# A change to a kernel

A Trainium2 kernel in raw Bass. Each change is traced through the code before it is run; then its result is given, and at the end why.

## The inputs

From the reference program:

~~~python
kernel_name = 'mk_metaformer_d4_conv_nhwc768_r4_90e6b5'
~~~

The reference program's inputs, by name, type and shape:

~~~text
x: float32 [1, 16, 16, 192]
L0_conv_wq: float32 [12, 16, 192]
L0_conv_bq: float32 [12, 16]
L0_conv_wk: float32 [12, 16, 192]
L0_conv_bk: float32 [12, 16]
L0_conv_wv: float32 [12, 16, 192]
L0_conv_bv: float32 [12, 16]
L0_conv_rel_pos_h: float32 [31, 16]
L0_conv_rel_pos_w: float32 [31, 16]
L0_conv_proj_w: float32 [192, 192]
L0_conv_proj_b: float32 [192]
L0_ffn_Wg: float32 [192, 8]
L0_ffn_W1: float32 [8, 192, 768]
L0_ffn_b1: float32 [8, 768]
L0_ffn_W2: float32 [8, 768, 192]
L0_ffn_b2: float32 [8, 192]
L1_conv_qkv_w: float32 [192, 576]
L1_conv_qkv_b: float32 [576]
L1_conv_proj_w: float32 [192, 192]
L1_conv_proj_b: float32 [192]
L1_conv_rel_pos_h: float32 [63, 16]
L1_conv_rel_pos_w: float32 [63, 16]
L1_ffn_Wr: float32 [192, 8]
L1_ffn_br: float32 [8]
L1_ffn_Wfc: float32 [8, 192, 768]
L1_ffn_bfc: float32 [8, 768]
L1_ffn_Wproj: float32 [8, 768, 192]
L1_ffn_bproj: float32 [8, 192]
L2_conv_qkv_w: float32 [192, 576]
L2_conv_qkv_b: float32 [576]
L2_conv_proj_w: float32 [192, 192]
L2_conv_proj_b: float32 [192]
L2_conv_rel_pos_h: float32 [63, 16]
L2_conv_rel_pos_w: float32 [63, 16]
L2_ffn_ln1_w: float32 [192]
L2_ffn_ln2_w: float32 [192]
L2_ffn_c_attn_w: float32 [576, 192]
L2_ffn_c_proj_w: float32 [192, 192]
L2_ffn_w_g: float32 [8, 192]
L2_ffn_c_fc: float32 [8, 192, 768]
L2_ffn_c_proj_e: float32 [8, 768, 192]
L3_conv_gate_w: float32 [8, 192]
L3_conv_w1: float32 [8, 768, 192]
L3_conv_b1: float32 [8, 768]
L3_conv_w2: float32 [8, 192, 768]
L3_conv_b2: float32 [8, 192]
L3_conv_ws1: float32 [768, 192]
L3_conv_bs1: float32 [768]
L3_conv_ws2: float32 [192, 768]
L3_conv_bs2: float32 [192]
L3_ffn_Wg_s: float32 [1, 192, 384]
L3_ffn_Wu_s: float32 [1, 192, 384]
L3_ffn_Wd_s: float32 [1, 384, 192]
L3_ffn_Wg_r: float32 [8, 192, 384]
L3_ffn_Wu_r: float32 [8, 192, 384]
L3_ffn_Wd_r: float32 [8, 384, 192]
L3_ffn_W_router: float32 [192, 8]
L3_ffn_expert_bias: float32 [8]
~~~

## The kernel

This version passes the check below. Parts that the changes do not touch are left out, as marked.

~~~python
from contextlib import ExitStack
import concourse.bass as bass
# ... lines 3 to 8 stand in the diff
AX = mybir.AxisListType
P = 128
SIDE = 16
T = SIDE * SIDE
TT = T // P
C = 192
KC = 2
CH = C // KC
CR = C - P
NH = 12
HD = C // NH
SLOT = 64
PAIRS = NH // 2
GROUPS = NH // 4
REL = 2 * SIDE - 1
RELS = 2 * REL
RELW = RELS * NH
RELH = RELW // KC
E = 8
# ... lines 28 to 32 left out
CONST = {}
_at = 0
for _name, _n in (("ident", P), ("earlier", P), ("ones", P), ("iota", E), ("onehot", TT * 2 * SIDE), ("rowhot", TT * SIDE), ("places", 64),
                  ("causal", P)):
    CONST[_name] = slice(_at, _at + _n)
    _at += _n
CONST_W = _at
ATTN = (dict(rel=True, eps=1e-6), dict(rel=True, eps=1e-6), dict(rel=True, eps=1e-6), dict(rel=False, eps=1e-5))
MOE = (
    dict(n=8, act="relu", b=True, rbias=False, over_all=True, cap=False, eps=1e-5),
    dict(n=8, act="gelu_tanh", b=True, rbias=True, over_all=False, cap=False, eps=1e-5),
    dict(n=8, act="gelu", b=False, rbias=False, over_all=False, cap=True, eps=1e-5),
    dict(n=9, act="gelu", b=True, rbias=False, over_all=False, cap=False, eps=1e-6),
    dict(n=9, act="glu", b=False, rbias=True, over_all=False, cap=False, eps=1e-5),
)
CHUNKS = 2 * HB
ROWS = (P, CR + 1)
SLOTS = 3 * T
EARLY = SLOTS - 2 * T
USED = SLOTS - 32
GROUP_KINDS = (("static",) * 2 + ("dynamic",) * 4, ("static",) * 2 + ("dynamic",) * 4, ("static",) * 4,
               ("shared",) * 2 + ("static",) * 2 + ("dynamic",) * 4, ("shared",) * 2 + ("static",) * 2 + ("dynamic",) * 4)
GROUP0 = [sum(len(kinds) for kinds in GROUP_KINDS[:m]) for m in range(6)]
SHARED = [kinds.count("shared") for kinds in GROUP_KINDS]
ROUTED = [len(kinds) - SHARED[m] for m, kinds in enumerate(GROUP_KINDS)]
ROUTED0 = [sum(ROUTED[:m]) for m in range(6)]
DYN0 = [sum(kinds.count("dynamic") for kinds in GROUP_KINDS[:m]) for m in range(6)]
OPEN = (0, 1, None, 2, 3)
BIAS = (0, 1, None, 2, None)
# ... lines 62 to 67 stand in the diff
LN_OF = {(kind, n): TT * (k + (2 if k >= BLOCKS.index(("attn", 3)) else 1)) for k, (kind, n) in enumerate(BLOCKS)}
def metaformer_kernel(nc, a, out):
    ctx = ExitStack()
    with ctx:
        def sb(name, shape, dt=F32):
            return ctx.enter_context(nc.sbuf_tensor(name, shape, dt))
        def sem(name):
            return ctx.enter_context(nc.semaphore(name))
        x = sb("x", [P, TT, C])
        tln = sb("tln", [P, TT, C])
        stats = {eps: sb(f"stats_{name}", [P, TT, 9]) for name, eps in (("a", 1e-6), ("b", 1e-5))}
        moments = sb("moments", [P, TT, 2])
        minus_half = sb("minus_half", [P, TT])
        rstd = sb("rstd", [P, TT])
        xn = sb("xn", [P, TT, C + 1])
        xT = sb("xT", [P, KC, T])
        consts = sb("consts", [P, CONST_W])
        ident = consts[:, CONST["ident"]]
# ... lines 86 to 122 left out
        disp = sb("disp", [P, TT, USED], F32R)
        xn_hi, xn_lo = sb("xn_hi", [P, TT, 2 * P], F32R), sb("xn_lo", [P, TT, 2 * P], F32R)
        hplace = sb("hplace", [P, 768])
        hT = sb("hT", [P, CHUNKS * P])
        yplace = sb("yplace", [P, C])
        ylast = sb("ylast", [P, C])
        combT = sb("combT", [P, 2, T])
        wr = sb("wr", [P, 5, KC, E])
        rbias = sb("rbias", [P, 2, TT, E])
        b1T = sb("b1T", [9 * CHUNKS, 3, P])
        lnw = sb("lnw", [CH, 2, KC])
        lnm = sb("lnm", [P, KC])
        later = sb("later", [P, SLOTS - EARLY])
        many = sb("many", [E, E])
        block_id = sb("block_id", [1, 16])
# ... lines 138 to 148 stand in the diff
        rden = sb("rden", [P, TT])
        place = sb("place", [P, TT, E])
        spot = sb("spot", [P, TT, E])
        spots = sb("spots", [P, 2, TT, E])
        spot1 = sb("spot1", [P, 2, TT])
        spot2 = sb("spot2", [P, TT])
        g2 = sb("g2", [P, TT])
        g21 = sb("g21", [P, TT])
        over = sb("over", [E, E])
        blocks = sb("blocks", [E, 1])
        begun = sb("begun", [1, 16, E])
        owner = sb("owner", [1, 16], U32)
        gates = sb("gates", [P, TT, E + 1])
        scratch = nc.dram_tensor("rel_scratch", [3, T, RELW], F32, kind="Internal").ap()
        b1_rows = nc.dram_tensor("b1_rows", [3, 9 * CHUNKS, P], F32, kind="Internal").ap()
        bank = [ctx.enter_context(nc.psum_tensor(f"bank{i}", [P, 512], F32)) for i in range(8)]
        B_QT0, B_QK, B_REL, B_V = (0, 2), (1, 2), (3, 4, 5, 6), (7, 5, 5, 5)
        B_KT, B_QT_FIRST, B_QT_SECOND, B_QT_REST = (0, 1, 2), 3, (0, 1), 4
# ... lines 167 to 173 stand in the diff
        mw_in = [sem(f"moe_small_in{i}") for i in range(5)]
        w1_in = [sem(f"expert_pair_w1_in{p}") for p in range(4)]
        w2_in = [sem(f"expert_pair_w2_in{p}") for p in range(4)]
        b1_in, b1_out, b1_row_in, lnm_in = sem("b1_in"), sem("b1_rows_out"), sem("b1_rows_in"), sem("lnm_in")
        sh_w1_in, sh_w2_in = sem("shared_w1_in"), sem("shared_w2_in")
        rel_out = [sem(f"rel_to_dram{t}") for t in range(TT)]
        rel_in = [sem(f"rel_from_dram{t}") for t in range(TT)]
        y_out = sem("result_out")
        dve_own, minus_half_ready = sem("dve_own"), sem("minus_half_ready")
        pool_ready, warm_ready = sem("pool_constants_ready"), sem("warm_up_operand_ready")
        kst_ready = sem("k_onehots_ready")
        var_ready, rstd_ready, xn_ready = sem("var_ready"), sem("rstd_ready"), sem("xn_ready")
        xT_psum, xT_act, xT_dve = sem("xT_psum"), sem("xT_act"), sem("xT_dve")
        qTs_psum, qTs_ready = sem("qTs_psum"), sem("qTs_ready")
        qk_psum, k_ready = sem("qk_psum"), sem("k_ready")
        rel_psum, rel_dve, rel_act = sem("rel_psum"), sem("rel_copied_dve"), sem("rel_copied_act")
        q_ready, q_rel_ready, q_clear = sem("q_ready"), sem("q_rel_ready"), sem("q_rel_cleared")
        q_rel_pool = sem("q_rel_ready_pool")
        kw_psum, kw_act, kw_dve = sem("keys_w_psum"), sem("keys_w_act"), sem("keys_w_dve")
        v_psum, v_ready = sem("v_psum"), sem("v_ready")
        kT_psum, kT_dve, kT_act = sem("kT_psum"), sem("kT_dve"), sem("kT_act")
        qT_psum, qT_dve, qT_act = sem("qT_psum"), sem("qT_dve"), sem("qT_act")
        s_psum, nmax_ready, exp_ready = sem("scores_psum"), sem("nmax_ready"), sem("exp_ready")
        rinv_ready, rwide_ready, scale_psum = sem("rinv_ready"), sem("rinv_widened"), sem("o_scales_psum")
        scale_ready = sem("o_scales_copied")
        pT_psum, pT_dve, pT_act = sem("pT_psum"), sem("pT_dve"), sem("pT_act")
        o_psum, o_ready = sem("o_psum"), sem("o_ready")
        proj_psum = sem("proj_psum")
        tables_ready, pad_ready, thirds_ready = sem("slot_tables_ready"), sem("weight_rows_cleared"), sem("lnm_cleared")
# ... lines 203 to 208 stand in the diff
        disp_ready, disp2_ready = sem("static_dispatch_ready"), sem("dynamic_dispatch_ready")
        part2_ready, comb1_ready = sem("dynamic_gate_parts_ready"), sem("dynamic_combine_half_ready")
        comb_ready, comb2_ready = sem("static_combine_ready"), sem("dynamic_combine_ready")
        xd_psum, xd_act, xd_dve = sem("static_tokens_psum"), sem("static_tokens_act"), sem("static_tokens_dve")
        xd2_psum, xd2_act, xd2_dve = sem("dynamic_tokens_psum"), sem("dynamic_tokens_act"), sem("dynamic_tokens_dve")
        w1c_act, w1c_pool, w1c_dve = sem("block_w1_copied_act"), sem("block_w1_copied_pool"), sem("block_w1_copied_dve")
        w2c_act, w2c_pool, w2c_dve = sem("block_w2_copied_act"), sem("block_w2_copied_pool"), sem("block_w2_copied_dve")
        hp_psum, hp_ready = sem("hidden_psum"), sem("hidden_ready")
        silu_ready, glu_ready = sem("silu_ready"), sem("glu_ready")
        hT_psum, hT_act, hT_dve = sem("hiddenT_psum"), sem("hiddenT_act"), sem("hiddenT_dve")
        combT_psum, combT_ready = sem("combT_psum"), sem("combT_ready")
        yp_psum, yp_ready, sum_psum = sem("group_out_psum"), sem("group_out_ready"), sem("sum_psum")
        sh_psum, acc_done = sem("shared_out_psum"), sem("result_ready")
        def ln_bank(t, rows):
            return bank[B_LN[t]][0:rows, 0:KC * P].rearrange("p (k n) -> p k n", k=KC)
# ... lines 224 to 269 left out
        def _(sp):
# ... lines 271 to 315 left out
            def load_small(m):
# ... lines 317 to 322 left out
                if MOE[m]["rbias"]:
                    for t in range(TT):
                        sp.dma_start(rbias[:, m // 4, t], a[f"M{m}_rbias"].partition_broadcast(P)).then_inc(mw_in[m], 16)
# ... lines 326 to 328 left out
            sp.dma_start(ident, a["consts"][:, CONST["ident"]]).then_inc(ident_in, 16)
            sp.dma_start(wqkv[0:CH, 0], a["A0_wqkv"]).then_inc(wqkv0_in, 16)
            load_attn(0)
            sp.dma_start(consts[:, P:], a["consts"][:, P:]).then_inc(c_in, 16)
# ... lines 333 to 337 left out
            for kind, n in BLOCKS:
                if kind == "attn":
# ... lines 340 to 417 left out
        def _(pool):
# ... lines 419 to 434 left out
            for t in range(TT):
                at = CONST["onehot"].start + t * 2 * SIDE
                oh = consts[:, at:at + 2 * SIDE].unsqueeze(1).broadcast_to([P, NH, 2 * SIDE])
                pool.tensor_copy(k_st[:, t, :, HD:HD + 2 * SIDE], oh).then_inc(kst_ready, 1)
                at = CONST["rowhot"].start + t * SIDE
                oh = consts[:, at:at + SIDE].unsqueeze(1).broadcast_to([P, NH, SIDE])
                pool.tensor_copy(q_st[:, t, :, HD + SIDE:HD + 2 * SIDE], oh).then_inc(kst_ready, 1)
            def attn(n):
# ... lines 443 to 453 left out
                for p in range(PAIRS):
# ... lines 455 to 459 left out
                    for h in range(2):
                        pool.tensor_copy(wide[:, h], rinv[:, p % 2, h].unsqueeze(2).broadcast_to([P, TT, 32])).then_inc(rwide_ready, 1)
            def slot_tables():
                for at in range(0, SLOTS - EARLY, CAP):
                    pool.tensor_scalar(later[:, at:at + CAP], consts[:, CONST["places"]], float(32 + at), None, ALU.add)\
# ... lines 465 to 467 left out
                pool.tensor_scalar(many[:, :], consts[0:E, CONST["iota"]], 32.0, None, ALU.mult).then_inc(tables_ready, 1)
                for k in range(4):
                    pool.wait_ge(tables_ready, tables + 1 + k)
                    pool.tensor_scalar(block_id[:, 4 * k:4 * k + 4], consts[0:1, CONST["iota"]][:, 0:4], 4.0, float(k), ALU.mult, ALU.add)\
                        .then_inc(tables_ready, 1)
            def moe(m):
# ... lines 474 to 477 left out
                for first, end in ends:
                    at = min(first, P)
                    ins = pool.tensor_tensor(xn_lo[:, :, first:end], xn[:, :, at:at + end - first], xn_hi[:, :, first:end].bitcast(F32), ALU.subtract)
# ... lines 481 to 483 left out
                for t in range(TT):
                    pool.wait_ge(disp_ready, TT * m + t + 1)
                    pool.tensor_tensor(comb[:, t, 0:places].rearrange("p (e c) -> p e c", e=E),
                                       disp[:, t, 0:places].bitcast(F32).rearrange("p (e c) -> p e c", e=E),
                                       gates[:, t, 0:E].unsqueeze(2).broadcast_to([P, E, width(m)]), ALU.mult)\
# ... lines 489 to 492 left out
                if MOE[m]["b"]:
                    n = MOE[m]["n"]
                    pool.wait_ge(tail_ready, 2 * OPEN[m] + 1)
                    pool.tensor_copy(comb[:, :, USED:USED + n], gates[:, :, 0:n]).then_inc(tail_ready, 1)
                pool.wait_ge(owner_ready, OPEN[m] + 1)
                _, ids = nc.values_load_multi_w_load_instructions(owner[0:1, 4:8], engines=[mybir.EngineType.Pool], min_val=0, max_val=E - 1)
                n1, n2 = w1_width(m), a[f"M{m}_w2"].shape[2]
                def w1_copy(d):
                    if d:
                        pool.wait_ge(hp_psum, 2 * (GROUP0[m] + SHARED[m] + STATIC_GROUPS + d))
                    else:
                        for p in range(4):
                            pool.wait_ge(w1_in[p], 16 * W1_LOADS[m])
                        pool.wait_ge(b1_row_in, 16 * (OPEN[m] + 1 if MOE[m]["b"] else 3))
                    pool.tensor_copy(sw1[:, 1, 0:n1], rw1[:, bass.ds(ids[d], 1), 0:n1].rearrange("p a n -> p (a n)")).then_inc(w1c_pool, 1)
                def w2_copy(d):
                    if d:
                        pool.wait_ge(yp_psum, ROUTED0[m] + STATIC_GROUPS + d)
                    else:
                        for p in range(4):
                            pool.wait_ge(w2_in[p], 16 * (m + 1))
                    pool.tensor_copy(sw2[:, 1, 0:n2], rw2[:, bass.ds(ids[d], 1), 0:n2].rearrange("p a n -> p (a n)")).then_inc(w2c_pool, 1)
                w1_copy(0)
                pool.wait_ge(part2_ready, OPEN[m] + 1)
                for t in range(TT):
                    part = comb[:, t, EARLY:USED]
                    pool.tensor_scalar(part, later[:, 0:USED - EARLY], spot1[:, 0, t:t + 1], g21[:, t:t + 1], ALU.is_equal, ALU.mult)\
                        .then_inc(comb1_ready, 1)
                w2_copy(0)
                for d in range(1, 4):
                    w1_copy(d)
# ... lines 524 to 529 stand in the diff
            for kind, n in BLOCKS:
                if kind == "attn":
                    if n == 3:
                        ln(nln)
                        nln += 1
                    if n > 0:
                        ln(nln)
                        nln += 1
                    attn(n)
                else:
                    ln(nln)
                    nln += 1
                    moe(n)
        @block.scalar
        def _(act):
            def x_transposed(k, weight):
                kind, n = BLOCKS[k]
# ... lines 547 to 556 left out
                ins.then_inc(xT_act, 1)
            def attn(n):
# ... lines 559 to 590 left out
                def exps(p, *heads):
                    for h in heads or range(2):
                        act.wait_ge(nmax_ready, 2 * (n * PAIRS + p) + h + 1)
                        for t in range(TT):
                            act.activation(probs[:, p % 2, h, t, 0:keys_of(n, t)], scores_bank(p, h)[:, t, 0:keys_of(n, t)], ACT.Exp,
                                           bias=nmax[:, p % 2, h, t:t + 1],
# ... lines 597 to 621 left out
                scales(2)
                if n == 0:
                    act.wait_ge(b1T_ready, 2)
                    act.dma_start(b1_rows[:, 0:E * CHUNKS].rearrange("i r n -> r i n"), b1T[0:E * CHUNKS]).then_inc(b1_out, 16)
                    act.dma_start(b1_rows[2, E * CHUNKS:], b1T[E * CHUNKS:, 2]).then_inc(b1_out, 16)
            def moe(m):
                cfg = MOE[m]
                glu, sh = cfg["act"] == "glu", SHARED[m]
                n1, n2 = w1_width(m), a[f"M{m}_w2"].shape[2]
                act.wait_ge(xn_ready, LN_OF[("moe", m)])
                if split_rows(m):
                    act.activation(xn_hi[:, :, 0:C], xn[:, :, 0:C], ACT.Copy)
                    act.activation(xn_hi[:, :, C:], xn[:, :, P:C], ACT.Copy).then_inc(xn_hi_ready, 1)
                else:
                    act.activation(xn_hi[:, :, 0:C + 1], xn[:, :, :], ACT.Copy).then_inc(xn_hi_ready, 1)
                if m == 0:
# ... lines 638 to 646 stand in the diff
                        act.wait_ge(hp_psum, 2 * at + 1)
                        if g:
                            act.wait_ge(glu_ready, g)
                        act.activation(silu_g, bank[B_HP[at % 2][0]][:, 0:HB * P], ACT.Silu).then_inc(silu_ready, 1)
                        return
                    for b in range(2):
                        act.wait_ge(hp_psum, 2 * at + b + 1)
                        if at and b:
                            act.wait_ge(hT_psum, 2 * at)
                        act.activation(hplace[:, b * 384:(b + 1) * 384], bank[B_HP[at % 2][b]][:, 0:384], FUNC[cfg["act"]])\
                            .then_inc(hp_ready, 1)
                def turned(g):
                    at = GROUP0[m] + g
                    for b in range(2 if g < sh and not glu else 1):
                        act.wait_ge(hT_psum, 2 * at + b + 1 if not glu else 2 * GROUP0[4] + g + 1)
                        act.activation(hT[:, b * 384:(b + 1) * 384], bank[B_HT[b]][:, 0:384], ACT.Copy).then_inc(hT_act, 1)
                def w1_copy(d):
                    if d:
                        act.wait_ge(hp_psum, 2 * (GROUP0[m] + sh + STATIC_GROUPS + d))
                    else:
                        for p in range(4):
                            act.wait_ge(w1_in[p], 16 * W1_LOADS[m])
                        act.wait_ge(b1_row_in, 16 * (OPEN[m] + 1 if cfg["b"] else 3))
# ... lines 670 to 681 left out
                slots = 2 * T if cfg["cap"] else T
                if cfg["cap"]:
                    act.activation(xdT[:, 0, 0:slots], bank[B_XD[0]][:, 0:slots], ACT.Copy, scale=lnm[:, 0:1]).then_inc(xd_act, 1)
# ... lines 685 to 690 left out
                act.activation(xdT[:, 0, 0:slots], bank[B_XD[0]][:, 0:slots], ACT.Copy).then_inc(xd_act, 1)
# ... lines 692 to 696 left out
                act.wait_ge(owner_ready, OPEN[m] + 1)
# ... lines 698 to 700 left out
                act.wait_ge(xd2_psum, 2 * OPEN[m] + 1)
                act.activation(xdT[:, 0, EARLY:USED], bank[B_XD[0]][:, 0:USED - EARLY], ACT.Copy).then_inc(xd2_act, 1)
# ... lines 703 to 707 left out
                    if g + 1 < ROUTED[m]:
                        hidden(sh + g + 1)
                    if 3 <= g + 2 < ROUTED[m]:
                        w1_copy(g)
                    if 3 <= g + 1 < ROUTED[m]:
                        w2_copy(g - 1)
            for k, (kind, n) in enumerate(BLOCKS):
                x_transposed(k, LN_WEIGHT.get((kind, n)))
                if kind == "attn":
                    attn(n)
                else:
                    moe(n)
        @block.tensor
        def _(pe):
            def columns(of, m, t, c):
# ... lines 723 to 729 stand in the diff
                    pe.wait_ge(xn_ready, 2 * n + t + 1)
                    for c in range(KC):
                        at, rows = (c * P, (P, CR + 1)[c]) if moe_next else (c * CH, CH)
                        if BLOCKS[k] == ("moe", 4) and c:
                            pe.matmul(bank[B_LN[t]][CR:P, P:2 * P], xn[:, t, P:C], ident, start=True, stop=True)
# ... lines 735 to 741 stand in the diff
            def attn(n, k):
                if n == 0:
                    pe.wait_ge(wqkv0_in, 16)
                else:
                    pe.wait_ge(aw_in[n], 96 if ATTN[n]["rel"] else 32)
                pe.wait_ge(xT_act, k + 1)
                pe.wait_ge(xT_dve, k + 1)
                if ATTN[n]["rel"]:
                    for h in range(KC):
                        for c in range(KC):
                            ins = pe.matmul(bank[B_QT0[h]][0:CH, 0:T], wqkv[0:CH, n % 2, c, h * CH:(h + 1) * CH],
                                            xT[0:CH, c, :], start=(c == 0), stop=(c == KC - 1))
                        ins.then_inc(qTs_psum, 1)
                def values(*tiles):
                    for t in tiles:
# ... lines 757 to 831 left out
                stay_warm((0, 1, 1, 0)[n], B_S[0][0])
# ... lines 833 to 835 left out
                def scores(p):
# ... lines 837 to 861 left out
                scores(0)
                scores(1)
# ... lines 864 to 910 left out
                stay_warm(3, B_PT[0])
                probs_transposed(0)
                scores(2)
                scores(3)
                probs_transposed(1)
                scales(0)
                scores(4)
# ... lines 918 to 920 left out
                scores(5)
# ... lines 922 to 925 left out
                project(0)
                scales(2)
                values_summed(2)
                project(1)
                project(2)
            def moe(m, k):
                cfg = MOE[m]
                glu, sh, w = cfg["act"] == "glu", SHARED[m], width(m)
                chunks = HB if glu else CHUNKS
                tail = bank[B_TAIL]
                sums = bank[B_SUM]
                opened = []
                slots = 2 * T if cfg["cap"] else T
                def into_sum(t):
                    opened.append(t)
# ... lines 941 to 964 stand in the diff
                              start=True, stop=True).then_inc(begun_psum, 1)
                def static_tokens():
                    if sh:
                        pe.wait_ge(glu_ready if glu else hp_ready, 1 if glu else 2 * GROUP0[m] + 2)
                    pe.wait_ge(xn_hi_ready, m + 1)
                    for t in range(TT):
                        pe.wait_ge(disp_ready, TT * m + t + 1)
                        for c in range(KC):
                            for q, part in enumerate((xn_hi, xn_lo)):
                                if t == 0 and c == 0 and q == 1:
                                    pe.wait_ge(xn_lo_ready, m + 1)
                                ins = pe.matmul(bank[B_XD[c]][0:rows_of(m, c), 0:slots], columns(part, m, t, c), disp[:, t, 0:slots],
                                                start=(t == 0 and q == 0), stop=(t == TT - 1 and q == 1))
                            if t == TT - 1:
                                ins.then_inc(xd_psum, 1)
                def dynamic_tokens():
                    pe.wait_ge(glu_ready if glu else hp_ready, sh + 1 if glu else 2 * (GROUP0[m] + sh) + 2)
                    for t in range(TT):
                        pe.wait_ge(disp2_ready, TT * OPEN[m] + t + 1)
                        for c in range(KC):
                            for q, part in enumerate((xn_hi, xn_lo)):
                                ins = pe.matmul(bank[B_XD[c]][0:rows_of(m, c), 0:USED - EARLY], columns(part, m, t, c), disp[:, t, EARLY:],
# ... lines 987 to 989 left out
                def used(r, n):
                    return n - 1 if r == ROUTED[m] - 1 and not cfg["cap"] else n
                def up(g):
# ... lines 993 to 998 left out
                    elif kind == "static":
                        if r == 0:
                            pe.wait_ge(xd_act, m + 1)
                            if not cfg["cap"]:
                                pe.wait_ge(b1_row_in, 16 * (OPEN[m] + 1 if cfg["b"] else 3))
                        for p in range(r * n // 2, (r + 1) * n // 2):
                            pe.wait_ge(w1_in[p], 16 * W1_LOADS[m])
                    else:
                        d = DYN0[m] + r - STATIC_GROUPS
                        if r == STATIC_GROUPS:
                            pe.wait_ge(xd2_act, OPEN[m] + 1)
                            pe.wait_ge(xd2_dve, OPEN[m] + 1)
                        pe.wait_ge(w1c_act, d + 1)
                        pe.wait_ge(w1c_pool, d + 1)
                        pe.wait_ge(w1c_dve, 2 * (d + 1) - OPEN[m] - (r == ROUTED[m] - 1))
# ... lines 1014 to 1053 left out
                def down(g):
# ... lines 1055 to 1061 left out
                    else:
# ... lines 1063 to 1065 left out
                        pe.wait_ge(w2c_dve, 2 * (d + 1) - OPEN[m] - (r == ROUTED[m] - 1))
                    for c in range(chunks):
# ... lines 1068 to 1076 left out
                        for i in range(used(r, n)):
# ... lines 1078 to 1080 left out
                            else:
                                weights = rw2[:, r * n + i, c * C:(c + 1) * C] if kind == "static" else sw2[:, i, c * C:(c + 1) * C]
                                ins = pe.matmul(tail[i * w:(i + 1) * w, YP], hT[:, c * P + i * w:c * P + (i + 1) * w], weights,
# ... lines 1084 to 1089 left out
                def turn_combine(r):
                    if r == 0:
                        pe.wait_ge(comb_ready, TT * (m + 1))
                    if r == STATIC_GROUPS and not cfg["cap"]:
                        pe.wait_ge(comb2_ready, TT * (OPEN[m] + 1))
                        pe.wait_ge(tail_ready, 2 * OPEN[m] + (2 if cfg["b"] else 1))
                    for t in range(TT):
                        pe.transpose(bank[B_HT[t]][:, CT], comb[:, t, r * P:(r + 1) * P], ident).then_inc(combT_psum, 1)
                def add(r):
                    last = r == ROUTED[m] - 1
                    pe.wait_ge(yp_ready, ROUTED0[m] + r + 1)
                    if last and cfg["b"]:
                        pe.wait_ge(b2_in, 16 * (OPEN[m] + 1))
                    for t in range(TT):
                        tokens = combT[:, r % 2, t * P:(t + 1) * P]
                        if last:
                            pe.matmul(bank[B_LAST[t]][:, 0:C], tokens, (yplace if cfg["cap"] else ylast)[:, :], start=True, stop=True).then_inc(sum_psum, 1)
                        else:
                            ins = pe.matmul(sums[:, t * C:(t + 1) * C], tokens, yplace[:, :], start=into_sum(t), stop=(r == ROUTED[m] - 2),
                                            skip_group_check=True)
                    if r == ROUTED[m] - 2:
                        ins.then_inc(sum_psum, 1)
                router()
                if sh:
                    up(0)
                    positions()
                    up(1)
                    static_tokens()
                    first_blocks()
                    for g in range(sh):
                        turn(g)
# ... lines 1121 to 1129 stand in the diff
                    up(0)
                    up(1)
                turn_combine(0)
                if not cfg["cap"]:
                    dynamic_tokens()
                for r in range(ROUTED[m]):
                    if r and r + 1 < ROUTED[m]:
                        up(sh + r + 1)
                    turn(sh + r)
                    if r:
                        add(r - 1)
                    down(sh + r)
                add(ROUTED[m] - 1)
            pe.wait_ge(warm_ready, 1)
            nln = 0
            for k, (kind, n) in enumerate(BLOCKS):
                if (kind, n) == ("attn", 3):
# ... lines 1147 to 1149 left out
                (attn if kind == "attn" else moe)(n, k)
        @block.vector
        def _(dve):
            own = [0]
            def then(ins):
                own[0] += 1
                ins.then_inc(dve_own, 1)
            def settle():
                dve.wait_ge(dve_own, own[0])
            def ln(n, src, eps, dst=xn, src_at=None, first=0, ones_column=None):
                for t in range(first, TT):
                    if src_at is not None:
                        dve.wait_ge(dve_own, src_at[t])
                    then(dve.bn_stats(stats[eps][:, t, 0:6], src[:, t, :]))
                settle()
                for t in range(TT):
                    dve.bn_aggr(moments[:, t, :], stats[eps][:, t, :]).then_inc(var_ready, 1)
                if ones_column is not None:
                    then(dve.memset(xn[:, :, C:], ones_column))
                    settle()
# ... lines 1170 to 1173 left out
            def x_transposed(k, weight):
                kind, n = BLOCKS[k]
# ... lines 1176 to 1185 left out
                ins.then_inc(xT_dve, 1)
            def attn(n):
# ... lines 1188 to 1190 left out
                if ATTN[n]["rel"]:
                    dve.wait_ge(aw_in[n], 96 if n else 80)
                    then(dve.tensor_scalar(bq4, bqkv[:, 0:C], scale, None, ALU.mult))
                    for h in range(KC):
                        dve.wait_ge(qTs_psum, KC * n + h + 1)
                        dve.tensor_scalar(qTs[:, h, :], bank[B_QT0[h]][0:CH, 0:T], bq_col[:, n, h:h + 1], None, ALU.add)\
                            .then_inc(qTs_ready, 1)
                    settle()
                if n == 0:
                    dve.wait_ge(pool_ready, 5)
                def values():
                    dve.wait_ge(v_psum, TT * (n + 1))
                    for t in range(TT):
                        vp = bank[B_V[n]][:, t * C:(t + 1) * C].rearrange(heads, h=NH)
                        if ATTN[n]["rel"]:
                            ins = dve.tensor_tensor(v_st[:, t, :, 0:HD], vp, bqkv[:, 2 * C:3 * C].rearrange(heads, h=NH), ALU.add)
# ... lines 1207 to 1210 left out
                def key(t):
                    dve.wait_ge(qk_psum, TT * n + t + 1)
                    kp = bank[B_QK[t]][:, C:2 * C].rearrange(heads, h=NH)
                    if ATTN[n]["rel"]:
                        ins = dve.tensor_tensor(k_st[:, t, :, 0:HD], kp, bqkv[:, C:2 * C].rearrange(heads, h=NH), ALU.add)
# ... lines 1216 to 1218 left out
                def query(t):
                    qp = bank[B_QK[t]][:, 0:C].rearrange(heads, h=NH)
                    if ATTN[n]["rel"]:
                        ins = dve.scalar_tensor_tensor(q_st[:, t, :, 0:HD], qp, scale, bq4.rearrange(heads, h=NH),
                                                       ALU.mult, ALU.add)
# ... lines 1224 to 1226 left out
                def biased():
                    for t in range(TT if ATTN[n]["rel"] else 0):
                        then(dve.tensor_tensor(xb[:, t, :], src[:, t, :], bproj[:, :], ALU.add))
                def keysT(b):
                    dve.wait_ge(kT_psum, 3 * n + b + 1)
                    first = SLOT if n == 0 else 0
                    last = SLOT + HD + SIDE if n == 0 else P
                    dve.tensor_copy(kT[first:last, 2 * b:2 * b + 2, :], bank[B_KT[b]][first:last, :].rearrange("p (a t) -> p a t", a=2))\
# ... lines 1235 to 1270 left out
                def row_max(p, *heads):
                    for h in heads or range(2):
                        dve.wait_ge(s_psum, 2 * (n * PAIRS + p) + h + 1)
                        if n == 3:
                            mask = consts[:, CONST["causal"]].unsqueeze(1).broadcast_to([P, TT, P])
                            own_keys = bank[B_S[p % 2][h]][:, 0:TT * (T - P) + TT * P].rearrange("p (a k) -> p a k", k=P)[:, 0:4:3]
                            then(dve.tensor_tensor(own_keys, own_keys, mask, ALU.add))
                            settle()
# ... lines 1279 to 1322 left out
                scaled(1)
                turned(5)
                scaled(2)
                settle()
                at = []
                for t in range(TT):
                    dve.wait_ge(proj_psum, TT * n + t + 1)
                    then(dve.tensor_tensor((tln if n == 3 else x)[:, t], bank[B_PROJ[t]][:, 0:C], (tln if n == 3 else xb)[:, t], ALU.add))
                    at.append(own[0])
                return at
            def moe(m):
                cfg = MOE[m]
                glu, sh, w, cap = cfg["act"] == "glu", SHARED[m], width(m), cfg["cap"]
                n1, n2 = w1_width(m), a[f"M{m}_w2"].shape[2]
                iota = consts[:, CONST["iota"]]
# ... lines 1338 to 1368 stand in the diff
                                              1.0, sel[:, :, :], ALU.add, ALU.mult))
                settle()
                for t in range(TT):
                    dve.tensor_tensor(disp[:, t, 0:w * E].rearrange("p (e c) -> p e c", e=E),
                                      consts[:, CONST["places"]][:, 0:w].unsqueeze(1).broadcast_to([P, E, w]),
                                      place[:, t, :].unsqueeze(2).broadcast_to([P, E, w]), ALU.is_equal).then_inc(disp_ready, 1)
# ... lines 1375 to 1381 stand in the diff
                    dve.wait_ge(expl_ready, 2 * (m + 1))
                    then(dve.tensor_tensor(chosen[:, :, :], expl[:, :, :], sel[:, :, :], ALU.mult))
                    settle()
                    then(dve.tensor_reduce(csum[:, :], chosen[:, :, :], AX.X, ALU.add))
                    if cfg["over_all"]:
                        then(dve.tensor_reduce(den[:, :], expl[:, :, :], AX.X, ALU.add))
                    settle()
                    then(dve.reciprocal(rden[:, :], (den if cfg["over_all"] else csum)[:, :]))
                    settle()
                    for t in range(TT):
                        ins = dve.tensor_scalar(gates[:, t, 0:E], chosen[:, t, :], rden[:, t:t + 1], None, ALU.mult)
                        if t == 0:
                            then(ins)
                    ins.then_inc(gates_ready, 1)
                    if not cap:
                        then(dve.scalar_tensor_tensor(g2[:, :], csum[:, :], 1.0, rden[:, :], ALU.subtract, ALU.mult))
                        then(dve.scalar_tensor_tensor(g21[:, :], csum[:, :], 2.0, rden[:, :], ALU.subtract, ALU.mult))
                def static_tokens():
                    dve.wait_ge(xd_psum, 2 * m + 2)
                    slots = 2 * T if cap else T
                    to, of = xdT[0:rows_of(m, 1), 1, 0:slots], bank[B_XD[1]][0:rows_of(m, 1), 0:slots]
# ... lines 1403 to 1406 left out
                def dynamic_dispatch():
                    dve.wait_ge(begun_psum, OPEN[m] + 1)
                    start = tail[:, RT + 40:RT + 40 + E]
                    then(dve.tensor_tensor(begun[:, :, 1:E], start[0:1, 1:E].unsqueeze(1).broadcast_to([1, 16, E - 1]),
                                           block_id[:, :].unsqueeze(2).broadcast_to([1, 16, E - 1]), ALU.is_le))
                    for t in range(TT):
                        then(dve.scalar_tensor_tensor(spot[:, t, :], start, 32.0, place[:, t, :], ALU.mult, ALU.add))
                    settle()
                    with nc.allow_low_precision(reason="whole numbers up to 7"):
                        dve.tensor_reduce(owner[:, :], begun[:, :, 1:E], AX.X, ALU.add).then_inc(owner_ready, 1)
                    then(dve.scalar_tensor_tensor(spots[:, 1], place[:, :, :], 33.0, spot[:, :, :], ALU.is_ge, ALU.mult))
                    settle()
                    then(dve.tensor_tensor(spots[:, 0], spots[:, 1], first[:, :, :], ALU.mult))
                    settle()
                    then(dve.tensor_reduce(spot1[:, :, :], spots[:, :, :, :], AX.X, ALU.add))
                    settle()
                    dve.tensor_tensor(spot2[:, :], spot1[:, 1], spot1[:, 0], ALU.subtract).then_inc(part2_ready, 1)
                    for t in range(TT):
                        then(dve.tensor_scalar(disp[:, t, EARLY:], later[:, 0:USED - EARLY], spot1[:, 0, t:t + 1], None, ALU.is_equal))
                    settle()
                    dve.wait_ge(part2_ready, OPEN[m] + 1)
                    for t in range(TT):
                        part = disp[:, t, EARLY:]
                        dve.scalar_tensor_tensor(part, later[:, 0:USED - EARLY], spot2[:, t:t + 1], part.bitcast(F32), ALU.is_equal, ALU.add)\
# ... lines 1431 to 1437 left out
                def w1_copy(d, i):
                    if d:
                        dve.wait_ge(hp_psum, 2 * (GROUP0[m] + sh + STATIC_GROUPS + d))
                    else:
                        for p in range(4):
                            dve.wait_ge(w1_in[p], 16 * W1_LOADS[m])
                        dve.wait_ge(b1_row_in, 16 * (OPEN[m] + 1 if cfg["b"] else 3))
# ... lines 1445 to 1460 left out
                def sums_so_far():
                    dve.wait_ge(sum_psum, SUMS_OF * m + 1)
                    then(dve.tensor_tensor(x[:, :, :], bank[B_SUM][:, 0:TT * C].rearrange("p (t c) -> p t c", t=TT), x[:, :, :], ALU.add))
                def group_out(r):
                    if r == ROUTED[m] - 1:
                        settle()
                        sums_so_far()
                    dve.wait_ge(yp_psum, ROUTED0[m] + r + 1)
                    if r == ROUTED[m] - 1 and not cap:
                        dve.tensor_copy(ylast[0:P - 32, :], tail[0:P - 32, YP]).then_inc(yp_ready, 1)
                    else:
                        dve.tensor_copy(yplace[:, :], tail[:, YP]).then_inc(yp_ready, 1)
                if cap:
                    gate()
                    static_tokens()
                    then(dve.tensor_tensor(x[:, :, :], x[:, :, :], tln[:, :, :], ALU.add))
# ... lines 1477 to 1482 left out
                else:
# ... lines 1484 to 1491 left out
                    dve.wait_ge(owner_ready, OPEN[m] + 1)
# ... lines 1493 to 1500 left out
                    dve.wait_ge(xd2_psum, 2 * OPEN[m] + 2)
                    dve.tensor_copy(xdT[0:rows_of(m, 1), 1, EARLY:USED], bank[B_XD[1]][0:rows_of(m, 1), 0:USED - EARLY]).then_inc(xd2_dve, 1)
# ... lines 1503 to 1509 left out
                    for t in range(TT):
                        part = comb[:, t, EARLY:USED]
                        dve.wait_ge(disp2_ready, TT * OPEN[m] + t + 1)
                        dve.wait_ge(comb1_ready, TT * OPEN[m] + t + 1)
# ... lines 1514 to 1531 left out
                settle()
                last = m == len(MOE) - 1
                for t in range(TT):
                    dve.wait_ge(sum_psum, SUMS_OF * m + 2 + t)
                    ins = dve.tensor_tensor(x[:, t, :], bank[B_LAST[t]][:, 0:C], x[:, t, :], ALU.add)
                    if last:
                        ins.then_inc(acc_done, 1)
                    else:
                        then(ins)
# ... lines 1541 to 1543 left out
            then(dve.memset(xn[:, :, C:], 1.0))
            for eps, part in stats.items():
                then(dve.memset(part[:, :, 6:8], 0.0))
                then(dve.memset(part[:, :, 8:9], C * eps))
            dve.wait_ge(x_in, 16)
            nln, at = 0, None
            for k, (kind, n) in enumerate(BLOCKS):
                if (kind, n) == ("attn", 3):
# ... lines 1552 to 1557 left out
                else:
                    ln(nln, x, (ATTN if kind == "attn" else MOE)[n]["eps"], src_at=at, ones_column=0.0 if (kind, n) == ("moe", 4) else None)
                nln += 1
                x_transposed(k, LN_WEIGHT.get((kind, n)))
                at = (attn if kind == "attn" else moe)(n)
def _layout(i):
# ... lines 1564 to 1573 left out
        both = np.concatenate([th[:REL], tw if n else tw[::-1]], 0).T
# ... lines 1575 to 1591 left out
    bias = [np.concatenate([i[f"L0_conv_b{n}"].reshape(C) for n in "qkv"]), i["L1_conv_qkv_b"], i["L2_conv_qkv_b"]]
    proj = [i["L0_conv_proj_w"].T, i["L1_conv_proj_w"], i["L2_conv_proj_w"], i["L2_ffn_c_proj_w"].T]
    for n in range(4):
        a[f"A{n}_wqkv"] = rows(qkv[n])
        a[f"A{n}_wproj"] = heads_padded(proj[n])
        if n < 3:
            a[f"A{n}_bqkv"] = bias[n]
            a[f"A{n}_bproj"] = i[f"L{n}_conv_proj_b"]
            a[f"A{n}_bq"] = np.ascontiguousarray(bias[n][:C].reshape(KC, CH).T)
# ... lines 1601 to 1619 left out
    c[:, CONST["ident"]] = np.eye(P)
    c[:, CONST["earlier"]] = np.triu(np.ones((P, P)), 1)
    c[:, CONST["ones"]] = 1.0
    c[:, CONST["iota"]] = np.arange(E)
    c[:, CONST["places"]] = np.arange(1, CAP + 1)
# ... lines 1625 to 1628 left out
    c[:, CONST["onehot"]] = hot.reshape(TT, P, 2 * SIDE).transpose(1, 0, 2).reshape(P, -1)
    row = (tok[:, None] // SIDE == np.arange(SIDE)).astype(np.float32)
    c[:, CONST["rowhot"]] = row.reshape(TT, P, SIDE).transpose(1, 0, 2).reshape(P, -1)
    c[:, CONST["causal"]] = np.where(tok[None, :P] > tok[:P, None], np.float32(NEG), np.float32(0.0))
    a["consts"] = c
# ... lines 1634 to 1649 left out
~~~

## The check

Each version is built for the chip and then run in the instruction-level simulator with its race detector on. The run must end, and the outputs must be finite and agree with the reference within bounds. A version can fail by a data race, a semaphore race, a deadlock, NaN or inf, wrong values, a read of memory that it has not written, or a refusal by the build. The simulator fills memory that was never written with NaN and refuses most reads of bytes that still belong to an earlier tile.

## Change 1, to the kernel above

~~~diff
--- before.py
+++ after.py
@@ -3,6 +3,7 @@
 from concourse import mybir
 F32 = mybir.dt.float32
 F32R = mybir.dt.float32r
+BF16 = mybir.dt.bfloat16
 U32 = mybir.dt.uint32
 ALU = mybir.AluOpType
 ACT = mybir.ActivationFunctionType
@@ -62,6 +63,7 @@
 W1_LOADS = (2, 4, 8, 10, 15)
 STATIC_GROUPS = 2
 SUMS_OF = 1 + TT
+WARM_LN, WARM_ROUTER = 4, 4
 FUNC = {"relu": ACT.Relu, "gelu_tanh": ACT.Gelu_apprx_tanh, "gelu": ACT.Gelu, "glu": ACT.Silu}
 BLOCKS = (("attn", 0), ("moe", 0), ("attn", 1), ("moe", 1), ("attn", 2), ("attn", 3), ("moe", 2), ("moe", 3), ("moe", 4))
 LN_WEIGHT = {("attn", 3): 0, ("moe", 2): 1}
@@ -138,11 +140,12 @@
         logits = sb("logits", [P, TT, E])
         top8 = sb("top8", [P, TT, 8])
         top_i = sb("top_i", [P, TT, 8], U32)
-        top_f = sb("top_f", [P, TT, 2])
         nmax_l = sb("nmax_l", [P, TT])
         expl = sb("expl", [P, TT, E])
-        first = sb("first", [P, TT, E])
-        sel = sb("sel", [P, TT, E])
+        hits = sb("hits", [P, TT, 2, E])
+        first = hits[:, :, 0]
+        sel = sb("sel", [P, TT, E], BF16)
+        counting = sb("counting", [P, 2, P], BF16)
         chosen = sb("chosen", [P, TT, E])
         den = sb("den", [P, TT])
         csum = sb("csum", [P, TT])
@@ -167,7 +170,7 @@
         B_S, B_PT, B_O, B_PROJ = ((6, 7), (0, 1)), (2, 3), (4, 5, 4), (6, 7)
         B_LN, B_WARM, B_B1T = (7, 6), 0, 5
         B_HP, B_HT, B_TAIL, B_SUM = ((0, 1), (2, 3)), (5, 6), 7, 4
-        B_XD, B_LAST = (0, 1), (2, 3)
+        B_XD, B_LAST, B_COUNT = (0, 1), (2, 3), 5
         YP, CT, RT = slice(0, C), slice(HB * P, 4 * P), C
         x_in, ident_in, c_in, wqkv0_in = sem("x_in"), sem("identity_in"), sem("consts_in"), sem("first_wqkv_in")
         aw_in = [sem(f"attn_weights_in{i}") for i in range(4)]
@@ -203,6 +206,7 @@
         b1T_psum, b1T_ready = sem("b1T_psum"), sem("b1T_ready")
         r_psum, negm_ready, expl_ready = sem("router_psum"), sem("neg_logit_max_ready"), sem("exp_logits_ready")
         sel_ready, pos_psum, gates_ready = sem("selection_ready"), sem("positions_psum"), sem("gates_ready")
+        counting_ready, count_psum = sem("counting_tables_ready"), sem("counts_psum")
         blocks_ready, begun_psum, owner_ready = sem("overflow_blocks_ready"), sem("first_blocks_psum"), sem("block_owners_ready")
         ylast_clear, b2_in, tail_ready = sem("last_rows_cleared"), sem("b2_in"), sem("gate_columns_ready")
         xn_hi_ready, xn_lo_ready = sem("xn_high_ready"), sem("xn_low_ready")
@@ -524,6 +528,8 @@
                     if d > 1:
                         w2_copy(d - 1)
                 w2_copy(3)
+            pool.tensor_copy(counting[:, 0], consts[:, CONST["earlier"]]).then_inc(counting_ready, 1)
+            pool.tensor_copy(counting[:, 1], consts[:, CONST["ones"]]).then_inc(counting_ready, 1)
             slot_tables()
             pool.wait_ge(tables_ready, 13)
             nln = 1
@@ -638,9 +644,10 @@
                     act.wait_ge(b1_out, 32)
                     act.wait_ge(pad_ready, E)
                     act.dma_start(rw1[CR:CR + 1, :, 768:2 * 768], b1_row(0, 0, E)).then_inc(b1_row_in, 16)
+                scores = logits if cfg["rbias"] else bank[B_TAIL][:, RT:RT + TT * E].rearrange("p (t e) -> p t e", t=TT)
                 act.wait_ge(negm_ready, m + 1)
                 for t in range(TT):
-                    act.activation(expl[:, t, :], logits[:, t, :], ACT.Exp, bias=nmax_l[:, t:t + 1]).then_inc(expl_ready, 1)
+                    act.activation(expl[:, t, :], scores[:, t, :], ACT.Exp, bias=nmax_l[:, t:t + 1]).then_inc(expl_ready, 1)
                 def hidden(g):
                     at = GROUP0[m] + g
                     if glu:
@@ -723,7 +730,7 @@
                 return of[:, t, c * P:c * P + rows_of(m, c)]
             def x_transposed(k, n):
                 moe_next = BLOCKS[k][0] == "moe"
-                stay_warm(13 if BLOCKS[k] == ("attn", 3) else 5)
+                stay_warm(13 if BLOCKS[k] == ("attn", 3) else 5 if not moe_next or BLOCKS[k][1] > 2 else WARM_LN)
                 if k == 0:
                     pe.wait_ge(ident_in, 16)
                 for t in range(TT):
@@ -735,7 +742,8 @@
                             rows = CR
                         ins = pe.transpose(bank[B_LN[t]][0:rows, c * P:(c + 1) * P], xn[:, t, at:at + rows], ident)
                     ins.then_inc(xT_psum, 1)
-                stay_warm(2 if moe_next else 1)
+                if not moe_next:
+                    stay_warm(1)
             def stay_warm(times, b=B_WARM):
                 for _ in range(times):
                     pe.matmul(bank[b][:, 0:T], warm[:, 0:P], warm[:, :], start=True, stop=True)
@@ -941,24 +949,29 @@
                     return len(opened) == 1
                 def router():
                     pe.wait_ge(mw_in[m], {0: 16, 1: 48, 2: 48, 3: 16, 4: 48}[m])
-                    pe.wait_ge(xT_act, k + 1)
-                    pe.wait_ge(xT_dve, k + 1)
                     for t in range(TT):
+                        if t == 0:
+                            pe.wait_ge(xT_act, k + 1)
+                        else:
+                            pe.wait_ge(xT_dve, k + 1)
                         for c in range(KC):
                             rows = (P, CR)[c]
                             ins = pe.matmul(tail[:, RT + t * E:RT + (t + 1) * E], xT[0:rows, c, t * P:(t + 1) * P],
                                             wr[0:rows, m, c, :], start=(c == 0), stop=(c == KC - 1))
                     ins.then_inc(r_psum, 1)
                 def positions():
+                    if m == 0:
+                        pe.wait_ge(counting_ready, 2)
+                    pe.wait_ge(expl_ready, TT * (m + 1))
                     pe.wait_ge(sel_ready, m + 1)
-                    earlier, ones = consts[:, CONST["earlier"]], consts[:, CONST["ones"]]
+                    earlier, ones = counting[:, 0], counting[:, 1]
                     pe.matmul(tail[:, RT + 16:RT + 16 + E], earlier, sel[:, 0, :], start=True, stop=True)
                     pe.matmul(tail[:, RT + 16 + E:RT + 16 + 2 * E], ones, sel[:, 0, :], start=True, stop=False)
-                    ins = pe.matmul(tail[:, RT + 16 + E:RT + 16 + 2 * E], earlier, sel[:, 1, :], start=False, stop=True)
+                    pe.matmul(tail[:, RT + 16 + E:RT + 16 + 2 * E], earlier, sel[:, 1, :], start=False, stop=True).then_inc(pos_psum, 1)
                     if not cfg["cap"]:
                         for t in range(TT):
-                            ins = pe.matmul(tail[0:E, RT + 32:RT + 33], sel[:, t, :], ones[:, 0:1], start=(t == 0), stop=(t == TT - 1))
-                    ins.then_inc(pos_psum, 1)
+                            ins = pe.matmul(bank[B_COUNT][0:E, 0:1], sel[:, t, :], ones[:, 0:1], start=(t == 0), stop=(t == TT - 1))
+                        ins.then_inc(count_psum, 1)
                 def first_blocks():
                     pe.wait_ge(blocks_ready, OPEN[m] + 1)
                     pe.matmul(tail[:, RT + 40:RT + 40 + E], blocks[:, 0:1].broadcast_to([E, P]), consts[0:E, CONST["earlier"]][:, 0:E],
@@ -1121,9 +1134,9 @@
                         up(sh + g)
                         down(g)
                 else:
-                    stay_warm(5)
+                    stay_warm(WARM_ROUTER)
                     positions()
-                    stay_warm(2)
+                    stay_warm(1)
                     static_tokens()
                     if not cfg["cap"]:
                         first_blocks()
@@ -1338,31 +1351,23 @@
                 tail = bank[B_TAIL]
                 dve.wait_ge(r_psum, m + 1)
                 lp = tail[:, RT:RT + TT * E].rearrange("p (t e) -> p t e", t=TT)
+                scores = lp
                 if cfg["rbias"]:
                     dve.wait_ge(mw_in[m], 48)
                     then(dve.tensor_tensor(logits[:, :, :], lp, rbias[:, m // 4], ALU.add))
-                else:
-                    then(dve.tensor_copy(logits[:, :, :], lp))
-                settle()
+                    settle()
+                    scores = logits
                 for t in range(TT):
-                    then(dve.max(top8[:, t, :], logits[:, t, :]))
+                    then(dve.max(top8[:, t, :], scores[:, t, :]))
                 settle()
                 dve.tensor_scalar(nmax_l[:, :], top8[:, :, 0], -1.0, None, ALU.mult).then_inc(negm_ready, 1)
                 for t in range(TT):
-                    then(dve.max_index(top_i[:, t, :], top8[:, t, :], logits[:, t, :]))
+                    then(dve.max_index(top_i[:, t, :], top8[:, t, :], scores[:, t, :]))
                 settle()
-                then(dve.tensor_copy(top_f[:, :, :], top_i[:, :, 0:2]))
+                then(dve.tensor_tensor(hits[:, :, :, :], iota.unsqueeze(1).unsqueeze(1).broadcast_to([P, TT, 2, E]),
+                                       top_i[:, :, 0:2].unsqueeze(3).broadcast_to([P, TT, 2, E]), ALU.is_equal))
                 settle()
-                for t in range(TT):
-                    then(dve.tensor_scalar(first[:, t, :], iota, top_f[:, t, 0:1], None, ALU.is_equal))
-                settle()
-                for t in range(TT):
-                    ins = dve.scalar_tensor_tensor(sel[:, t, :], iota, top_f[:, t, 1:2], first[:, t, :], ALU.is_equal, ALU.add)
-                    if t:
-                        ins.then_inc(sel_ready, 1)
-                    else:
-                        then(ins)
-                settle()
+                dve.tensor_tensor(sel[:, :, :], hits[:, :, 0], hits[:, :, 1], ALU.add).then_inc(sel_ready, 1)
                 dve.wait_ge(sel_ready, m + 1)
                 dve.wait_ge(pos_psum, m + 1)
                 then(dve.scalar_tensor_tensor(place[:, :, :], tail[:, RT + 16:RT + 16 + TT * E].rearrange("p (t e) -> p t e", t=TT),
@@ -1375,7 +1380,8 @@
                 def overflow():
                     if m == 0:
                         dve.wait_ge(tables_ready, 13)
-                    then(dve.tensor_scalar(over[:, 1:E], many[:, 1:E], tail[0:E, RT + 32:RT + 33], None, ALU.is_lt))
+                    dve.wait_ge(count_psum, OPEN[m] + 1)
+                    then(dve.tensor_scalar(over[:, 1:E], many[:, 1:E], bank[B_COUNT][0:E, 0:1], None, ALU.is_lt))
                     settle()
                     dve.tensor_reduce(blocks[:, :], over[:, 1:E], AX.X, ALU.add).then_inc(blocks_ready, 1)
                 def gate():
~~~

### Trace

1. The hunks, in order.
- `BF16`, `WARM_LN`, `WARM_ROUTER`: constants.
- SBUF: `top_f` goes; `first` becomes `hits[:, :, 0]`; `sel` becomes bf16; new bf16 `counting`.
- `B_COUNT = 5`, the same bank as `B_HT[0]` and `B_B1T`.
- New semaphores `counting_ready`, `count_psum`.
- Pool: two copies from `consts` into `counting`, before `slot_tables()`.
- ScalarE: without `rbias` (m = 0, 2, 3) the Exp reads bank 7 (`B_TAIL`), columns 192 to 207.
- TensorE: fewer warm-up matmuls into bank 0; the router's waits split by `t`; `positions()` waits on `counting_ready` and `expl_ready`, uses bf16 operands, counts into bank 5.
- VectorE: `max` and `max_index` read PSUM directly; `hits` and `sel` are one instruction each; `overflow()` waits on `count_psum` and reads bank 5.

2. `counting`. Is it written before it is read, and from loaded constants? `positions()` at m = 0 waits `counting_ready >= 2`, both increments on Pool copies, so the read is ordered; later m follow on TensorE. The sources `earlier` and `ones` arrive with `c_in`. Pool's wait on `c_in` is in left-out lines 419 to 434; the one-hot copies and `slot_tables()` read columns of the same DMA around this point. Pool touches SBUF only, and 0 and 1 are exact in bf16.

3. The router's split waits. At t = 0 the matmuls read `xT[0:128, 0, 0:128]` and `xT[0:64, 1, 0:128]` after `xT_act >= k + 1` alone; t = 1 reads columns 128:256 after `xT_dve` too. Is token tile 0 written wholly by ScalarE? `ln_bank(t, rows)` holds both chunks of one tile in bank `B_LN[t]`, (7, 6), which fits one engine per tile. It matters twice: the router writes bank 7, which is `B_LN[0]`, so the reader of that bank must be done. If ScalarE takes t = 0, `xT_act` covers both. The bodies of both `x_transposed` functions are left out, so this is not decided.

4. Bank 7 read by two engines, m = 0. VectorE: `wait_ge(r_psum, 1)`, then `max(top8[:, t], lp[:, t])` for t = 0, 1, `settle()`, then `tensor_scalar(nmax_l, ...).then_inc(negm_ready, 1)`, and directly after it `max_index(top_i[:, t, :], top8[:, t, :], scores[:, t, :])` for t = 0, 1. With `rbias=False`, `scores` is `lp`: bank 7, columns 192:200 and 200:208, all 128 partitions.
ScalarE: `wait_ge(negm_ready, 1)`, then `activation(expl[:, t, :], scores[:, t, :], ACT.Exp, ...)`, with `scores` the same bank 7 columns.
Does anything order the Exp against `max_index`? ScalarE is released by `negm_ready`, which rises before the `max_index` pair in VectorE's stream. `max_index` increments only `dve_own`, on which no printed ScalarE line waits. VectorE waits on `expl_ready` only in `gate()`, far later. For m = 0 ScalarE also waits `b1_out >= 32` and `pad_ready >= 8`, both earlier in its stream, and neither depends on `max_index`. The two pairs of reads are therefore unordered and start from the same event.

5. Is a read beside a read harmless? In the old code both engines read `logits` in SBUF, and the only PSUM read was VectorE's copy, settled before `negm_ready`. Now both reads are in PSUM. The Trainium skill, "PSUM — Partial Sum Buffer", states that any two of TensorE, ScalarE and VectorE on one bank and quadrant at once raise `PSUM_COLLISION`, ScalarE reading against VectorE reading included, and that colliding readers mostly get wrong data. All four quadrants of bank 7 are shared here. This is an unordered bank conflict at m = 0, again at m = 2 (`negm_ready >= 3`) and m = 3 (`>= 4`). At m = 1 and m = 4 both read `logits` in SBUF and no conflict arises.

6. TensorE's `positions()` writes into bank 7, columns 208 to 223. Against ScalarE's Exp: `pe.wait_ge(expl_ready, TT * (m + 1))` gives 2, 6, 10 for m = 0, 2, 4, and ScalarE adds 2 per m, so this closes. Against `max_index`: `sel_ready >= m + 1` rises after two `settle()` calls. Can the new wait deadlock? The Exp needs `negm_ready`, hence `r_psum`, issued before `positions()`; it comes before `hidden()` in ScalarE's stream, so it needs nothing later from TensorE. No cycle. This wait orders TensorE against ScalarE only and leaves step 4 open.

7. `count_psum`. TensorE increments once per m without cap: m = 0, 1, 3, 4 give 1, 2, 3, 4. `overflow()` waits `OPEN[m] + 1` = 1, 2, 3, 4, which agrees. The group on bank 5 has `start=(t == 0)`, its own `first_mm`, output `[8, 1]`. `pos_psum` now rises on the third matmul; VectorE then reads bank 7 while the count matmuls write bank 5, a different bank.

8. Bank 5 reuse. Who else touches it? After the count: `turn_combine(0)` and `turn` write `B_HT[0]`. Both come after `first_blocks()`, which waits `blocks_ready >= OPEN[m] + 1`; that rises on the reduce following the `settle()` after the bank 5 read, so the read is complete. With shared groups the order is `positions()`, `up(1)`, `static_tokens()`, `first_blocks()`, `turn(g)`: the same protection. Before the count: for m = 3, 4 the previous block is an MoE whose ScalarE copies read bank 5 in `turned`; these precede the Exp in ScalarE's stream, and the down matmuls that consume `hT` feed `sum_psum`, the residual and `sel_ready`. The waits in `down` and the readers of `CT` are left out. For attention, `B_O` and `B_V` readers feed the projection that `sel_ready` depends on.

9. The new VectorE operands. `hits` compares fp32 `iota` with uint32 `top_i`, values 0 to 7, exact in fp32; `settle()` separates `max_index`, `hits` and `sel`. Both inputs start at partition 0. `sel` is 0 or 1 in bf16; prefix counts up to 256 accumulate in fp32 PSUM. `first` keeps shape `[P, TT, E]`, is written each m, and is read in `dynamic_dispatch()` after those settles. All four kinds of matmul have bf16 on both sides. The PSUM page names the `max_index` pair among instructions with PSUM inputs; whether a builder accepts the mixed-dtype compare or the bf16 add, the Trainium skill does not say.

10. Removed warm-up matmuls carried no waits or increments, and bank 0 only receives fewer writes. The removed `settle()` after `sel` is covered by `dve.wait_ge(sel_ready, m + 1)`, since `sel` is now one instruction. SBUF growth is under 1 KiB per partition.

11. Weighing. The printed lines show one fault: ScalarE's Exp and VectorE's `max_index` read bank 7 in every quadrant with no semaphore between them, first at m = 0, the second block. The missing order exists on every schedule. The router split of step 3 is undecided and would also be a data race if it failed. A refusal of the new operand mixes would come earlier but rests on nothing printed. The forecast is a data race, a PSUM bank conflict on bank 7; a pass would need the detector to tolerate cross-engine reads of one bank.

Verdict before the run: it fails with a data race (chance of passing: 25 in 100).

### Result

The version failed with a data race.

~~~text
PsumBankConflict: PSUM bank conflict (core 0): Activation READ(bank7) and the earlier DVE READ(bank7) both use PSUM bank 7, partitions 0-31, and nothing orders them: the earlier instruction is DVE instruction #77 and engine Activation is only synchronized with DVE instructions through #75.
Prior Instruction I-4920 : DVE MaxIndex out=[dt.uint32@top_i_set+8:[[16, 128], [1, 8]]] in=[dt.float32@top8_set+8:[[16, 128], [1, 8]], dt.float32@bank7_set+200:[[512, 128], [1, 8]]]  update:S[dve_own]++1
Current Instruction I-1028 : ACT Activation wait:S[neg_logit_max_ready]>=1 out=[dt.float32@expl_set:[[16, 128], [1, 8]]] in=[dt.float32@bank7_set+192:[[512, 128], [1, 8]], dt.float32@nmax_l_set:[[2, 128], [1, 1]], 1, 0] func=ActivationFunctionType.Exp  update:S[exp_logits_ready]++1
~~~

## Trying a fix

Steps 4 and 5 found this fault: instruction #77 is VectorE's `max_index` at bank 7 column 200, while the Exp at column 192 waits only `neg_logit_max_ready` >= 1, which covers #75. A repair must raise `negm_ready` after both settled `max_index` reads, which cures m = 0, 2 and 3 together.

~~~diff
--- before.py
+++ after.py
@@ -1361,8 +1361,8 @@
                     then(dve.max(top8[:, t, :], scores[:, t, :]))
                 settle()
-                dve.tensor_scalar(nmax_l[:, :], top8[:, :, 0], -1.0, None, ALU.mult).then_inc(negm_ready, 1)
                 for t in range(TT):
                     then(dve.max_index(top_i[:, t, :], top8[:, t, :], scores[:, t, :]))
                 settle()
+                dve.tensor_scalar(nmax_l[:, :], top8[:, :, 0], -1.0, None, ALU.mult).then_inc(negm_ready, 1)
                 then(dve.tensor_tensor(hits[:, :, :, :], iota.unsqueeze(1).unsqueeze(1).broadcast_to([P, TT, 2, E]),
                                        top_i[:, :, 0:2].unsqueeze(3).broadcast_to([P, TT, 2, E]), ALU.is_equal))
~~~

With the move, `settle()` completes both `max_index` reads before `negm_ready` rises, so every Exp follows them. VectorE's next bank 7 read waits `pos_psum`, which follows `expl_ready` through TensorE, so the other direction closes too. No count, wait or address changes, and no cycle arises. The split router waits and the left-out readers of bank 5 remain the risk, mostly at later blocks that the stopped run did not reach. Chance of passing: 87 in 100.

The patched version passed the check.

The run confirms that the settled `max_index` reads now precede `negm_ready`, and the check passes; the patched version was not run on a chip. It cures the fault and keeps the direct bank 7 reads. It gives up the overlap of Exp with `max_index`, also at m = 1 and 4, where both read `logits` in SBUF and need no such order. Raising `negm_ready` later is therefore not the only repair, as "must" above had it: a further ScalarE wait on `sel_ready >= m + 1`, only without `rbias`, would order the same reads and spare those two.

## Why change 1 failed

The Trainium skill, "PSUM — Partial Sum Buffer", gives the deciding rule: two engines must not use one bank and quadrant at once, even for two reads of disjoint columns. By that page a chip is harmed when the reads overlap: it raises `PSUM_COLLISION` and the readers mostly get wrong data. In the original kernel both instructions read `logits` in SBUF, and the copy out of PSUM was settled before `negm_ready`.

The trace in hindsight. Steps 4 and 5 decided it, and they hold.

Steps 2, 3 and 8 rested partly on left-out lines: Pool's wait on `c_in`, the bodies of `x_transposed`, and the waits in `down`. The failing version built and ran, which settles step 9's doubt about a refusal of the mixed-dtype compare and the bf16 add. The patched version keeps the router's split waits, the wait on `expl_ready` and the bank 5 count, so the check accepts steps 3, 6, 7 and 8; on a chip, not run. The same conflict at m = 2 and m = 3 follows from the code, but the failing run stopped at m = 0.

To carry over. When a change drops a PSUM-to-SBUF copy so that consumers read the bank directly, list every engine that now reads or writes that bank. Check that semaphores order each cross-engine pair that shares a quadrant of it, reads against reads and disjoint columns included.
